# A change to a kernel

A Trainium2 kernel in raw Bass. Each change is traced through the code before it is run; then its result is given, and at the end why.

## The inputs

From the reference program:

~~~python
kernel_name = 'mk_gnn_preln_d1_gnn_r32_729cb2'
~~~

The reference program's inputs, by name, type and shape:

~~~text
x: float32 [3125, 160]
src: int32 [50000]
dst: int32 [50000]
edge_attr_4: float32 [50000, 4]
node_vec1: float32 [3125, 1]
L0_gnn_wm000: float32 [64, 1, 64]
L0_gnn_wm011: float32 [64, 1, 32]
L0_gnn_wm101: float32 [32, 1, 32]
L0_gnn_wm110: float32 [32, 1, 64]
L0_gnn_lm0: float32 [64, 64]
L0_gnn_lm1: float32 [32, 32]
L0_gnn_wu000: float32 [64, 64, 64]
L0_gnn_wu011: float32 [64, 32, 32]
L0_gnn_wu101: float32 [32, 64, 32]
L0_gnn_wu110: float32 [32, 32, 64]
L0_gnn_lu0: float32 [64, 64]
L0_gnn_lu1: float32 [32, 32]
~~~

## The kernel

This version passes the check below. Parts that the changes do not touch are left out, as marked.

~~~python
from contextlib import ExitStack
import numpy as np
import concourse.bass as bass
from concourse import mybir
def gnn_layer(nc, x, src, dst, edge_attr, wm000, wm011, wm101, wm110, lm0, lm1,
              wu000, wu011, wu101, wu110, lu0, lu1, out):
    f32, i32 = mybir.dt.float32, mybir.dt.int32
    ALU, ACT, AX = mybir.AluOpType, mybir.ActivationFunctionType, mybir.AxisListType
    N, D = x.shape
    E = src.shape[0]
    M0, M1 = lm0.shape[0], lm1.shape[0]
    V = 3 * M1
    P = 128
    NB = 25
    B = N // NB
    assert B * NB == N and B <= P and M0 + V == D
    EC = -(-E // P)
    TAIL = E - (P - 1) * EC
    assert 0 < TAIL <= EC
    SC = 17
    NSC = EC // SC
    assert NSC * SC == EC
    REC = 6
    GT = 2
    GE = GT * P
    NG = (E - NB) // GE + NB
    NSLOT = 8
    NPART = 4
    AHEAD = 3
    NT = NG * GT
    DUMP = P * NT
    NPAD = P * EC - E
    GH, GD, GR, GV = 0, D, 2 * D, 2 * D + 3 * M0
    GW = GV + M1
    HALF = GW // 2
    NCH = -(-GW // P)
    GREST = GW - (NCH - 1) * P
    MAGIC = 12582912.0
    FAN_M = M0 + M1
    FAN0 = M0 * M0 + M1 * M1
    FAN1 = 2 * M0 * M1
    C3 = 1.0 / np.sqrt(3.0)
    C0 = M0 * M0 // P
    C1 = M1 * M1 // P
    NC = C0 + C1
    TQ = 4
    HC = 16
    VA = M0 - 2 * HC
    NTC = NC - HC
    NQ = NTC // TQ
    assert 2 * M0 == P and NQ * TQ == NTC and VA % (2 * TQ) == 0
    h_dram = nc.dram_tensor("h_dram", (N, D), f32, kind="Internal").ap()
    t011_dram = nc.dram_tensor("t011_dram", (NB, B, M1 * M1), f32, kind="Internal").ap()
    h0t_dram = nc.dram_tensor("h0t_dram", (NB, M0, B), f32, kind="Internal").ap()
    rec_dram = nc.dram_tensor("rec_dram", (P * NT + NPAD, REC), f32, kind="Internal").ap()
    ctx = ExitStack()
    with ctx:
        def sb(name, shape, dt=f32):
            return ctx.enter_context(nc.sbuf_tensor(name, shape, dt))
        def sem(name):
            return ctx.enter_context(nc.semaphore(name))
        hx_sb = sb("hx_sb", [B, NB, D])
        G = sb("G", [P, NB, 2, HALF])
        ident = sb("ident", [P, P])
        Wm = sb("Wm", [P, NCH, D])
        W0 = sb("W0", [P, NC, M0])
        W101 = sb("W101", [M0, M1, M1])
        gblk_i = sb("gblk_i", [P, NG], i32)
        s = {n: sem(n) for n in (
            "nodes_loaded", "edges_loaded", "attrs_loaded", "zero_sent", "weights_loaded", "edge_memset",
            "consts_made", "weights_zeroed", "weights_scaled", "v", "counts_ready", "prefix_ready",
            "blocks_ready", "local_begun", "rows_ready", "h_ready", "h_stored", "var_ready", "std_ready", "scatters_begun", "staged0", "staged1",
            "scattered0", "scattered1", "G_zeroed")}
        hp = {n: sem(n) for n in (
            "h_staged", "h_transposed", "h_copied", "T011_ready", "T011_staged", "T011_stored",
            "linear_ready", "linear_added", "h0T_stored")}
        n_weights, loads, n_scaled = [], [], []
        EARLY = SC
        NEXT = 4 * SC
        HB = (NB + 1) // 2
        assert (NB + 1) * (NEXT - EARLY) <= HB * EC
        ZB = -(-NT * REC // GW)
        early = ExitStack()
        def eb(name, shape, dt=f32):
            return early.enter_context(nc.sbuf_tensor(name, shape, dt))
        h_sb = eb("h_sb", [B, NB, D])
        src_i = eb("src_i", [P, EC], i32)
        dst_i = eb("dst_i", [P, EC], i32)
        ea = eb("ea", [P, EC, 4])
        src_f = eb("src_f", [P, EC])
# ... lines 91 to 110 left out
        big = early.enter_context(nc.sbuf_tensor("one_hot_blocks", [P, NB + 1, EC], f32))
        scan = early.enter_context(nc.sbuf_tensor("running_places", [P, HB, EC], f32))
        tst = scan[0:B, :, :].rearrange("p b t -> p (b t)")[:, 0:M1 * M1]
        cps_bank = early.enter_context(nc.psum_tensor("count_prefix", [P, 512], f32))
        cps = cps_bank[:, 0:2 * (NB + 1)].rearrange("p (i b) -> p i b", i=2)
        psH = early.enter_context(nc.psum_tensor("psH", [P, 512], f32))
        psL = early.enter_context(nc.psum_tensor("psL", [P, 512], f32))
        psT0 = early.enter_context(nc.psum_tensor("psT0", [P, 2, 512], f32))
        with early, nc.Block() as block:
            @block.sync
            def _(sp):
# ... lines 122 to 138 left out
                def rows(r0, n, c0, w):
                    done = 0
                    while done < n:
                        c, p = divmod(r0 + done, P)
                        m = min(n - done, P - p)
                        sp.dma_start(Wm[p:p + m, c, c0:c0 + w.shape[1]], w[done:done + m, :]).then_inc(wl, 16)
                        done += m
                        loads.append(1)
# ... lines 147 to 167 left out
                sp.dma_start(h_dram.rearrange("(b p) f -> p b f", p=B), h_sb[:, :, :]).then_inc(s["h_stored"], 16)
                sp.sem_inc(hp["h0T_stored"], 16)
                sp.sem_inc(hp["T011_stored"], 16)
                with sp.Fori(0, NB) as b:
                    sp.wait_ge(hp["h_copied"], 2 * b + 2)
# ... lines 173 to 181 left out
            def _(pool):
                pool.memset(src_i[96:P, TAIL:EC], N).then_inc(s["edge_memset"], 1)
                pool.memset(dst_i[96:P, TAIL:EC], 0).then_inc(s["edge_memset"], 1)
                pool.memset(ea[96:P, TAIL:EC, :], 0.0).then_inc(s["edge_memset"], 1)
                pool.wait_ge(s["edge_memset"], 3)
                pool.memset(G[:, 0:ZB, :, :], 0.0).then_inc(s["consts_made"], 1)
                pool.memset(ones[:, :], 1.0).then_inc(s["consts_made"], 1)
                pool.memset(lower[:, :], 0.0).then_inc(s["consts_made"], 1)
                pool.memset(ident[:, :], 0.0).then_inc(s["consts_made"], 1)
                pool.wait_ge(s["consts_made"], 4)
                pool.affine_select(out=lower[:, :], in_=lower[:, :], compare_op=ALU.is_ge, fill=1.0,
                                   base=0, pattern=[[-1, P]], channel_multiplier=1).then_inc(s["consts_made"], 1)
                pool.affine_select(out=ident[:, :], in_=ident[:, :], compare_op=ALU.not_equal, fill=1.0,
                                   base=0, pattern=[[-1, P]], channel_multiplier=1).then_inc(s["consts_made"], 1)
                pool.iota(gidx[:, :], pattern=[[1, NG]], base=0, channel_multiplier=0,
                          allow_small_or_imprecise_dtypes=True).then_inc(s["consts_made"], 1)
                pool.wait_ge(s["consts_made"], 7)
                pool.memset(Wm[:, :, :], 0.0).then_inc(s["weights_zeroed"], 1)
                pool.memset(L1[:, :], 0.0).then_inc(s["weights_zeroed"], 1)
                pool.memset(G[:, ZB:NB, :, :], 0.0).then_inc(s["G_zeroed"], 1)
                pool.wait_ge(s["zero_sent"], 16)
                def step(t, slot):
                    pool.wait_ge(s[f"staged{slot}"], 4 * (t // 2 + 1))
                    for j in range(SC):
                        pool.indirect_dma_start(rec_dram, bass.IndirectOffsetOnAxis(ap=stage_row[:, slot, j:j + 1], axis=0),
                                                stage[:, slot, j, :], None).then_inc(s[f"scattered{slot}"], 16)
                with pool.Fori(0, NSC // 2) as i:
                    for slot in range(2):
                        pool.wait_ge(s[f"staged{slot}"], 4 * i + 4)
                        pool.sem_inc(s["scatters_begun"], 1)
                        for j in range(SC):
                            pool.indirect_dma_start(
                                rec_dram, bass.IndirectOffsetOnAxis(ap=stage_row[:, slot, j:j + 1], axis=0),
                                stage[:, slot, j, :], None).then_inc(s[f"scattered{slot}"], 16)
                for t in range(NSC // 2 * 2, NSC):
                    step(t, t % 2)
                pool.wait_ge(s["scattered0"], 16 * SC * ((NSC + 1) // 2))
                pool.wait_ge(s["scattered1"], 16 * SC * (NSC // 2))
            @block.scalar
            def _(act):
                act.wait_ge(s["blocks_ready"], 1)
                act.activation(local[:, :], blk[:, :], ACT.Copy, scale=-float(B), bias=1.0).then_inc(s["local_begun"], 1)
                act.wait_ge(s["attrs_loaded"], 32)
                act.wait_ge(s["edges_loaded"], 64)
                act.wait_ge(s["rows_ready"], 1)
                def step(c0, slot, value):
                    act.wait_ge(s[f"scattered{slot}"], value) if value is not None else None
                    cols = bass.ds(c0, SC)
                    act.activation(stage_row[:, slot, :], row_f[:, cols], ACT.Copy).then_inc(s[f"staged{slot}"], 1)
                    act.activation(stage[:, slot, :, 0], local[:, cols], ACT.Copy).then_inc(s[f"staged{slot}"], 1)
                    act.activation(stage[:, slot, :, 1].bitcast(i32), dst_i[:, cols], ACT.Copy
                                   ).then_inc(s[f"staged{slot}"], 1)
                    act.activation(stage[:, slot, :, 2:6], ea[:, cols, :], ACT.Copy).then_inc(s[f"staged{slot}"], 1)
                step(0, 0, None)
                act.wait_ge(s["rows_ready"], 2)
                step(SC, 1, None)
                step(2 * SC, 0, 16 * SC)
                step(3 * SC, 1, 16 * SC)
                act.wait_ge(s["var_ready"], 1)
                act.activation(mv[:, 3, :], mv[:, 1, :], ACT.Sqrt).then_inc(s["std_ready"], 1)
                act.wait_ge(s["weights_loaded"], 16 * n_weights[0])
                ws = s["weights_scaled"]
                n_scaled.append(0)
                def scaled(ap, c):
                    n_scaled[0] += 1
                    act.activation(ap, ap, ACT.Copy, scale=float(c)).then_inc(ws, 1)
                def scaled_rows(r0, n, c0, w, c):
                    done = 0
                    while done < n:
                        q, p = divmod(r0 + done, P)
                        m = min(n - done, P - p, P if p == 0 else 2 * M1 if p == 2 * M1 else M1)
                        scaled(Wm[p:p + m, q, c0:c0 + w], c)
                        done += m
                scaled_rows(GH, M0, 0, M0, 1 / np.sqrt(M0))
                scaled_rows(GD, M0, 0, M0, 1 / np.sqrt(FAN_M))
                scaled_rows(GV, M1, 0, M0, C3 / np.sqrt(FAN_M))
                for k in range(3):
                    scaled_rows(GH + M0 + k * M1, M1, M0 + k * M1, M1, 1 / np.sqrt(M1))
                    scaled_rows(GD + M0 + k * M1, M1, M0 + k * M1, M1, 1 / np.sqrt(FAN_M))
                    scaled_rows(GR + k * M0, M0, M0 + k * M1, M1, 1 / np.sqrt(FAN_M))
                scaled(W0[:, 0:C0, :], 1 / np.sqrt(FAN0))
                scaled(W0[:, C0:NC, :], C3 / np.sqrt(FAN0))
                scaled(W011[:, :, :], 1 / np.sqrt(FAN1))
                scaled(W101[:, :, :], 1 / np.sqrt(FAN1))
                scaled(L0[:, :], 1 / np.sqrt(M0))
                scaled(L1[:, :], 1 / np.sqrt(M1))
                act.wait_ge(s["rows_ready"], 3)
                with act.Fori(2, NSC // 2) as i:
                    for slot in range(2):
                        step(i * (2 * SC) + slot * SC, slot, i * (16 * SC))
                for t in range(NSC // 2 * 2, NSC):
                    step(t * SC, t % 2, 16 * SC * (t // 2))
            @block.tensor
            def _(pe):
                pe.wait_ge(s["consts_made"], 7)
                pe.wait_ge(s["counts_ready"], 1)
                pe.matmul(cps[:, 0, :], lower[:, :], cnt[:, :], start=True, stop=True)
                pe.matmul(cps[:, 1, :], ones[:, :], cnt[:, :], start=True, stop=True).then_inc(s["prefix_ready"], 1)
                pe.wait_ge(s["weights_scaled"], n_scaled[0])
                idn = ident[0:B, 0:B]
                with pe.Fori(0, NB) as b:
                    pe.wait_ge(hp["h_staged"], b + 1)
                    pe.transpose(psH[0:V, B:2 * B], hst[:, M0:D], idn)
                    pe.transpose(psH[0:M0, 0:B], hst[:, 0:M0], idn).then_inc(hp["h_transposed"], 1)
                    pe.wait_ge(hp["h_copied"], 2 * b + 2)
                    pe.wait_ge(hp["T011_staged"], b + 1)
                    for i in range(2):
                        last = pe.matmul(psT0[0:B, i, :], h0T[:, :],
                                         W011[:, i * 16:(i + 1) * 16, :].rearrange("p v w -> p (v w)"),
                                         start=True, stop=True)
                    last.then_inc(hp["T011_ready"], 1)
                    pe.wait_ge(hp["linear_added"], 2 * b + 2)
                    pe.matmul(psL[0:B, M0:D], h1T[:, :], L1[:, :], start=True, stop=True)
                    pe.matmul(psL[0:B, 0:M0], h0T[:, :], L0[:, :], start=True, stop=True
                              ).then_inc(hp["linear_ready"], 1)
            @block.vector
            def _(dve):
                n = [0]
                def link(ins):
                    n[0] += 1
                    ins.then_inc(s["v"], 1)
                    dve.wait_ge(s["v"], n[0])
                dve.wait_ge(s["edges_loaded"], 64)
                link(dve.tensor_copy(src_f[:, :], src_i[:, :]))
                link(dve.tensor_scalar(t1[:, :], src_f[:, :], 1.0 / B, 0.5 / B - 0.5, ALU.mult, ALU.add))
                link(dve.tensor_scalar(t2[:, :], t1[:, :], MAGIC, None, ALU.add))
                link(dve.tensor_scalar(blk[:, :], t2[:, :], -MAGIC, None, ALU.add))
                dve.sem_inc(s["blocks_ready"], 1)
                for b in range(NB + 1):
                    ins = dve.tensor_scalar(big[:, b, :], blk[:, :], float(b), 0.0, ALU.is_equal, ALU.add,
# ... lines 312 to 314 left out
                dve.wait_ge(s["v"], n[0])
                dve.sem_inc(s["counts_ready"], 1)
                dve.wait_ge(s["local_begun"], 1)
                link(dve.tensor_tensor(local[:, :], src_f[:, :], local[:, :], ALU.add))
                dve.wait_ge(s["prefix_ready"], 1)
                ceil0, ceil1, ngr, incl, first, base = (small[:, i, :] for i in range(6))
                link(dve.tensor_scalar(ceil0, cps[:, 1, :], 1.0 / GE, 0.5 - 0.5 / GE, ALU.mult, ALU.add))
                link(dve.tensor_scalar(ceil1, ceil0, MAGIC, None, ALU.add))
                link(dve.tensor_scalar(ngr, ceil1, -MAGIC, None, ALU.add))
# ... lines 324 to 326 left out
                link(dve.memset(first[:, NB:NB + 1], float(NG)))
                link(dve.scalar_tensor_tensor(base, first, float(GE), cps[:, 0, :], ALU.mult, ALU.add))
                def rank_columns(c0, c1, held):
                    w, cs = c1 - c0, slice(c0, c1)
                    places = scan[:, :, :].rearrange("p b t -> p (b t)")[:, 0:held * w].rearrange(
                        "p (b t) -> p b t", b=held)
                    for b0 in range(0, NB + 1, held):
                        for b in range(b0, b0 + held):
                            start = base if c0 == 0 else carry
                            ins = dve.tensor_tensor_scan(places[:, b - b0, :], big[:, b, cs], big[:, b, cs],
                                                         start[:, b:b + 1], ALU.add, ALU.bypass)
# ... lines 338 to 340 left out
                        if c1 < EC:
                            link(dve.tensor_copy(carry[:, b0:b0 + held], places[:, :, w - 1]))
                        link(dve.tensor_tensor(big[:, b0:b0 + held, cs], big[:, b0:b0 + held, cs], places, ALU.mult))
                    link(dve.tensor_reduce(t2[:, cs], big[:, :, cs].rearrange("p b t -> p t b"), AX.X, ALU.add))
                    link(dve.tensor_scalar(src_f[:, cs], t2[:, cs], -1.0, None, ALU.add))
                    link(dve.tensor_scalar(t1[:, cs], src_f[:, cs], 1.0 / P, 0.5 / P - 0.5, ALU.mult, ALU.add))
                    link(dve.tensor_scalar(t2[:, cs], t1[:, cs], MAGIC, None, ALU.add))
                    link(dve.tensor_scalar(t1[:, cs], t2[:, cs], -MAGIC, None, ALU.add))
                    link(dve.scalar_tensor_tensor(t2[:, cs], t1[:, cs], -float(P), src_f[:, cs],
                                                  ALU.mult, ALU.add))
                    link(dve.scalar_tensor_tensor(row_f[:, cs], t2[:, cs], float(NT), t1[:, cs], ALU.mult, ALU.add))
                    link(dve.tensor_scalar(t1[:, cs], blk[:, cs], float(NB), None, ALU.is_equal))
                    link(dve.tensor_scalar(t2[:, cs], src_f[:, cs], float(DUMP - NG * GE), None, ALU.add))
                    link(dve.tensor_tensor(t2[:, cs], t2[:, cs], row_f[:, cs], ALU.subtract))
                    link(dve.tensor_tensor(t2[:, cs], t2[:, cs], t1[:, cs], ALU.mult))
                    link(dve.tensor_tensor(row_f[:, cs], row_f[:, cs], t2[:, cs], ALU.add))
                    dve.sem_inc(s["rows_ready"], 1)
                rank_columns(0, EARLY, NB + 1)
                rank_columns(EARLY, NEXT, NB + 1)
# ... lines 360 to 364 left out
                def each(a):
                    return a.unsqueeze(2).broadcast_to([B, NB, D])
                link(dve.tensor_reduce(mv[:, 0, :], xv, AX.X, ALU.add))
                link(dve.tensor_scalar(mv[:, 0, :], mv[:, 0, :], 1.0 / D, None, ALU.mult))
                link(dve.tensor_tensor(xc, xv, each(mv[:, 0, :]), ALU.subtract))
                link(dve.tensor_tensor(sq, xc, xc, ALU.mult))
                link(dve.tensor_reduce(mv[:, 1, :], sq, AX.X, ALU.add))
                link(dve.tensor_scalar(mv[:, 1, :], mv[:, 1, :], 1.0 / D, 1e-5, ALU.mult, ALU.add))
                dve.sem_inc(s["var_ready"], 1)
                dve.wait_ge(s["std_ready"], 1)
                link(dve.reciprocal(mv[:, 2, :], mv[:, 3, :]))
                link(dve.tensor_tensor(sq, xc, each(mv[:, 2, :]), ALU.mult))
                link(dve.tensor_scalar(xc, sq, 0.0, None, ALU.max))
                dve.tensor_copy(h_sb[:, :, 0:M0], xc[:, :, 0:M0]).then_inc(s["h_ready"], 1)
# ... lines 379 to 381 left out
                gview = big[:, :, :].rearrange("p b t -> p (b t)")[:, 0:NB * NG].rearrange("p (b g) -> p g b", b=NB)
                link(dve.tensor_tensor(gview, gidx[:, :].unsqueeze(2).broadcast_to([P, NG, NB]),
                                       incl[:, None, 0:NB].broadcast_to([P, NG, NB]), ALU.is_ge))
                link(dve.tensor_reduce(gidx[:, :], gview, AX.X, ALU.add))
                link(dve.tensor_scalar(gblk_i[:, :], gidx[:, :], float(NB - 1), None, ALU.min))
                dve.sem_inc(hp["T011_staged"], 1)
                dve.sem_inc(hp["linear_added"], 2)
                dve.wait_ge(s["h_ready"], 2)
                with dve.Fori(0, NB) as b:
# ... lines 391 to 406 left out
        rec = sums.enter_context(nc.sbuf_tensor("rec", [P, NSLOT, GT, REC], f32))
        Z = sums.enter_context(nc.sbuf_tensor("Z", [P, NSLOT, GT, GW], f32))
        O = sums.enter_context(nc.sbuf_tensor("O", [P, NSLOT, GT, B], f32))
        rv = sums.enter_context(nc.sbuf_tensor("rv", [P, 2, GT, 3, M1], f32))
        nodes = sums.enter_context(nc.sbuf_tensor("node_numbers", [P, B], f32))
        gp = sums.enter_context(nc.psum_tensor("G_part", [P, NPART, 2, 512], f32))
# ... lines 413 to 417 left out
        LOOPS, LEFT = divmod(NG, NSLOT)
        assert LEFT >= AHEAD and NSLOT % NPART == 0
        rec_rows = rec_dram[0:P * NT, :].rearrange("(p t) c -> p t c", p=P)
        def groups(eng, body):
            with eng.Fori(0, LOOPS) as i:
                for slot in range(NSLOT):
                    body(i * NSLOT + slot, i, slot)
            for slot in range(LEFT):
                body(LOOPS * NSLOT + slot, LOOPS, slot)
        with sums, nc.Block() as block:
            @block.sync
            def _(sp):
                def load(g, turn, slot):
                    sp.wait_ge(q["G_part_ready"], g + 1)
                    sp.dma_start(rec[:, slot, :, :], rec_rows[:, bass.ds(g * GT, GT), :]).then_inc(rec_in[slot], 16)
                groups(sp, load)
            @block.gpsimd
            def _(pool):
                pool.iota(nodes[:, :], pattern=[[1, B]], base=1, channel_multiplier=0,
                          allow_small_or_imprecise_dtypes=True).then_inc(q["numbers_made"], 1)
                def gather(g, turn, slot):
                    pool.wait_ge(q["G_part_ready"], g + 1)
                    pool.wait_ge(rec_in[slot], turn * 16 + 16)
                    pool.sem_inc(q["gathers_begun"], 1)
                    for j in range(GT):
                        pool.indirect_dma_start(
                            Z[:, slot, j, 0:D], None, h_dram,
                            bass.IndirectOffsetOnAxis(ap=rec[:, slot, j, 1:2].bitcast(i32), axis=0)
                        ).then_inc(gathered[slot], 16)
                groups(pool, gather)
            @block.scalar
            def _(act):
                def scale_rows(g, turn, slot):
                    act.wait_ge(gathered[slot], turn * (16 * GT) + 16 * GT)
                    for j in range(GT):
                        act.activation(Z[:, slot, j, GD:GD + D], Z[:, slot, j, GH:GH + D], ACT.Copy,
                                       scale=rec[:, slot, j, 5:6]).then_inc(q["edge_products"], 1)
                        for k in range(1, 3):
                            lo = GR + k * M0
                            act.activation(Z[:, slot, j, lo:lo + M0], Z[:, slot, j, GH:GH + M0], ACT.Copy,
                                           scale=rec[:, slot, j, 2 + k:3 + k]).then_inc(q["edge_products"], 1)
                groups(act, scale_rows)
            @block.tensor
            def _(pe):
                pe.sem_inc(q["G_part_ready"], NSLOT)
                def product(g, turn, slot):
                    pe.wait_ge(q["products"], 3 * g + 3)
                    pe.wait_ge(q["edge_products"], 3 * GT * g + 3 * GT)
                    pe.wait_ge(q["G_added"], g + 1)
                    for j in range(GT):
                        for i in range(2):
                            last = pe.matmul(gp[0:B, slot % NPART, i, 0:HALF], O[:, slot, j, :],
                                             Z[:, slot, j, i * HALF:(i + 1) * HALF], start=j == 0, stop=j == GT - 1)
                    last.then_inc(q["G_part_ready"], 1)
                groups(pe, product)
            @block.vector
            def _(dve):
                dve.sem_inc(q["G_added"], NPART)
                dve.wait_ge(q["numbers_made"], 1)
                def add(g, slot, at):
                    dve.wait_ge(q["G_part_ready"], g + 1 + NSLOT)
                    dve.wait_ge(q["G_added"], g + NPART)
                    dve.tensor_tensor(G[0:B, bass.ds(at, 1), :, :], G[0:B, bass.ds(at, 1), :, :],
                                      gp[0:B, slot % NPART:slot % NPART + 1, :, 0:HALF], ALU.add).then_inc(q["G_added"], 1)
                def products(g, turn, slot):
                    c = rec[:, slot, :, :]
                    zs = Z[:, slot, :, :]
                    h = slot % 2
                    dve.wait_ge(rec_in[slot], turn * 16 + 16)
                    dve.wait_ge(q["G_part_ready"], g + 1)
                    dve.tensor_tensor(O[:, slot, :, :], nodes[:, None, :].broadcast_to([P, GT, B]),
                                      c[:, :, 0:1].broadcast_to([P, GT, B]), ALU.is_equal).then_inc(q["products"], 1)
                    dve.wait_ge(gathered[slot], turn * (16 * GT) + 16 * GT)
                    dve.tensor_tensor(rv[:, h, :, :, :], zs[:, :, M0:D].rearrange("p j (k u) -> p j k u", k=3),
                                      c[:, :, 2:5].unsqueeze(3).broadcast_to([P, GT, 3, M1]), ALU.mult
                                      ).then_inc(q["rv_step"], 1)
                    dve.tensor_tensor(zs[:, :, GR:GR + M0], zs[:, :, 0:M0], c[:, :, 2:3].broadcast_to([P, GT, M0]),
                                      ALU.mult).then_inc(q["products"], 1)
                    dve.wait_ge(q["rv_step"], g + 1)
                    dve.tensor_reduce(zs[:, :, GV:GW], rv[:, h, :, :, :].rearrange("p j k u -> p j u k"), AX.X, ALU.add
                                      ).then_inc(q["products"], 1)
                def block_numbers(g0, n):
                    return nc.values_load_multi_w_load_instructions(
                        gblk_i[0:1, bass.ds(g0, n)], engines=[mybir.EngineType.DVE], min_val=0, max_val=NB - 1)[1]
                for g in range(AHEAD):
                    products(g, 0, g)
                with dve.Fori(0, LOOPS) as i:
                    at = block_numbers(i * NSLOT, NSLOT)
                    for slot in range(NSLOT):
                        g = i * NSLOT + slot
                        products(g + AHEAD, i + (slot + AHEAD) // NSLOT, (slot + AHEAD) % NSLOT)
                        add(g, slot, at[slot])
                at = block_numbers(LOOPS * NSLOT, LEFT)
                for slot in range(LEFT):
                    if slot + AHEAD < LEFT:
                        products(LOOPS * NSLOT + slot + AHEAD, LOOPS, slot + AHEAD)
                    add(LOOPS * NSLOT + slot, slot, at[slot])
        up = ExitStack()
        def ub(name, shape):
            return up.enter_context(nc.sbuf_tensor(name, shape, f32))
        Gs = ub("Gs", [B, 2, GW])
        hs = ub("hs", [B, 2, D])
        GT_ = ub("GT", [P, 2, NCH, B])
        a_sb = ub("agg", [B, 2, D])
        a00 = ub("a00", [B, 2, 2, M0])
        a0T = ub("a0T", [P, 2, B])
        hb = ub("hb", [P, HC, B])
        pairsT = ub("pairsT", [P, 2, HC, B])
        t011 = ub("t011", [B, 2, M1, M1])
        pairs = ub("pairs", [B, 2, NTC * P])
        q3 = ub("q3", [B, 3, M1 * M1])
        PT = ub("PT", [P, 2, TQ, B])
        sumT = ub("sumT", [P, 2, B])
        fold = ub("fold", [P, M0])
        prod = ub("prod", [B, 3, 2, M1, M1])
        vsum = ub("vsum", [B, 2, 3, M1])
        res = ub("res", [B, 2, D])
        psA = up.enter_context(nc.psum_tensor("psA", [P, 2, 512], f32))
        psO = up.enter_context(nc.psum_tensor("psO", [P, 2, 512], f32))
        psT = up.enter_context(nc.psum_tensor("psT", [P, 2, 512], f32))
        psP = up.enter_context(nc.psum_tensor("psP", [P, 2, 512], f32))
        u = {n: sem(n) for n in (
            "block_staged", "preparing", "prepared", "T101_ready", "T101_used", "products_by_vector",
            "products_by_pool", "vsum_ready", "pairs_by_vector", "pairs_by_pool", "pairs_by_scalar", "pool_step",
            "chunks_transposed", "chunks_copied", "chunks_summed", "res_ready", "res_stored",
            "hb_in", "loads_begun", "fold_made", "sums_copied", "out0_ready")}
        NPREP = 5
        out_v = out.rearrange("(b p) f -> p b f", p=B)
        PREP_AT = (0, 1, 2)
        T_AT = 3
        VP = 16
        stored = [sem("stored0"), sem("stored1")]
        t011_in = [sem("t011_in0"), sem("t011_in1")]
        hs_in = [sem("hs_in0"), sem("hs_in1")]
        def pipelined(eng, step):
            loops = (NB - 2) // 2
            with eng.Fori(0, loops) as i:
                for slot in range(2):
                    step(i * 2 + slot, slot, i * 2 + slot + 1)
            for b in range(2 * loops, NB):
                step(b, b % 2, b + 1 if b + 1 < NB else None)
        def from_second(eng, step):
            step(0, 0)
            loops = (NB - 2) // 2
            with eng.Fori(0, loops) as i:
                for n in range(2):
                    step(i * 2 + n + 1, 1 - n)
            for b in range(2 * loops + 1, NB):
                step(b, b % 2)
        def pairs_free(b):
            return 1 if isinstance(b, int) and b == 0 else b * NQ - NQ + 2
        def vectors(a, slot):
            return a[:, slot, M0:D].rearrange("p (k u) -> p k u", k=3)
        with up, nc.Block() as block:
            @block.scalar
            def _(act):
                act.sem_inc(u["chunks_copied"], 2)
                act.sem_inc(u["prepared"], 1)
                def stage(b, slot):
                    act.activation(Gs[:, slot, :], G[0:B, bass.ds(b, 1), :, :].rearrange("p b i f -> p (b i f)"),
                                   ACT.Copy).then_inc(u["block_staged"], 1)
                def prepare(b, slot, part):
                    act.wait_ge(u["preparing"], 3 * b + 1 + part)
                    def copy(dst, of):
                        act.activation(dst, of, ACT.Copy).then_inc(u["prepared"], 1)
                    if part == 0:
                        copy(GT_[:, slot, 0:4, :], psA[:, 0, 0:4 * B].rearrange("p (c n) -> p c n", c=4))
                        copy(GT_[0:GREST, slot, 4, :], psA[0:GREST, 1, 0:B])
                    elif part == 1:
                        copy(a_sb[:, slot, :], psA[0:B, 0, 0:D])
                        copy(a00[:, slot, :, :], psA[0:B, 0, None, 0:M0].broadcast_to([B, 2, M0]))
                    else:
                        copy(a0T[:, slot, :], psA[:, 1, 0:B])
                def pair(b, slot, r):
                    row = 2 * HC + r
                    act.activation(pairs[:, slot, r * M0:(r + 1) * M0], a_sb[:, slot, 0:M0], ACT.Copy,
                                   scale=hs[:, slot, row:row + 1]).then_inc(u["pairs_by_scalar"], 1)
                def all_pairs(b, slot, rows):
                    act.wait_ge(u["prepared"], NPREP * b + 4)
                    act.wait_ge(hs_in[slot], (b - slot) * 8 + 16)
                    for r in rows:
                        pair(b, slot, r)
                def step(b, slot, nxt):
                    for c in range(NQ):
                        act.wait_ge(u["chunks_transposed"], b * NQ + c + 1)
                        act.wait_ge(u["chunks_summed"], b * NQ + c + 1)
                        act.activation(PT[:, c % 2, :, :], psP[:, c % 2, 0:TQ * B].rearrange("p (c n) -> p c n", c=TQ),
                                       ACT.Copy).then_inc(u["chunks_copied"], 1)
                        if nxt is not None:
                            if c in PREP_AT:
                                prepare(nxt, 1 - slot, PREP_AT.index(c))
                            if c > 0:
                                all_pairs(nxt, 1 - slot, range(VA * (c - 1) // (NQ - 1), VA * c // (NQ - 1)))
                    if not isinstance(b, int) or b + 2 < NB:
                        stage(b + 2, slot)
                    act.wait_ge(u["chunks_summed"], b * NQ + NQ + 2)
                    act.activation(sumT[:, slot, :], psO[:, slot, 0:B], ACT.Copy).then_inc(u["sums_copied"], 1)
                for i in range(2):
                    half = slice(i * M0, (i + 1) * M0)
                    act.activation(fold[half, :], ident[half, half], ACT.Copy).then_inc(u["fold_made"], 1)
                stage(0, 0)
                for part in range(3):
                    prepare(0, 0, part)
                all_pairs(0, 0, range(VA))
                stage(1, 1)
                pipelined(act, step)
            @block.tensor
            def _(pe):
                pe.sem_inc(u["chunks_summed"], 2)
                idn = ident[0:B, 0:B]
                def prepare(b, slot, part):
                    if part == 0:
                        pe.wait_ge(u["block_staged"], b + 1)
                        pe.wait_ge(u["prepared"], NPREP * b + 1)
                        for c in range(4):
                            pe.transpose(psA[:, 0, c * B:(c + 1) * B], Gs[:, slot, c * P:(c + 1) * P], idn)
                        last = pe.transpose(psA[0:GREST, 1, 0:B], Gs[:, slot, 4 * P:GW], idn)
                    elif part == 1:
                        pe.wait_ge(u["prepared"], NPREP * b + 3)
                        for c in range(NCH):
                            k = P if c < NCH - 1 else GREST
                            last = pe.matmul(psA[0:B, 0, 0:D], GT_[0:k, slot, c, :], Wm[0:k, c, :],
                                             start=c == 0, stop=c == NCH - 1)
                    else:
                        pe.wait_ge(u["prepared"], NPREP * b + 5)
                        last = pe.transpose(psA[:, 1, 0:B], a00[:, slot, :, :].rearrange("p i v -> p (i v)"), idn)
                    last.then_inc(u["preparing"], 1)
                def first_products(b, slot):
                    pe.wait_ge(u["T101_used"], b + 1)
                    pe.wait_ge(u["prepared"], NPREP * b + 6)
                    for i in range(2):
                        last = pe.matmul(psT[0:B, i, :], a0T[0:M0, slot, :],
                                         W101[:, i * 16:(i + 1) * 16, :].rearrange("p u w -> p (u w)"),
                                         start=True, stop=True)
                    last.then_inc(u["T101_ready"], 1)
                def fold_sums(b, slot):
                    pe.wait_ge(u["sums_copied"], b + 1)
                    pe.matmul(psO[0:B, slot, P:P + M0], sumT[:, slot, :], fold[:, :], start=True, stop=True
                              ).then_inc(u["out0_ready"], 1)
                def step(b, slot):
                    nxt = b + 1 if not isinstance(b, int) or b + 1 < NB else None
                    pe.wait_ge(u["pairs_by_vector"], b + 1)
                    pe.wait_ge(u["res_ready"], 2 * b + 1)
                    chunks = iter(range(NC))
                    def sum_chunk(pairs_T, ch):
                        turn = next(chunks)
                        half = slice(turn % 2 * M0, (turn % 2 + 1) * M0)
                        return pe.matmul(psO[half, slot, 0:B], W0[:, ch, :], pairs_T,
                                         start=turn < 2, stop=turn >= NC - 2)
                    for c in range(NQ + 1):
                        if c < NQ:
                            pe.wait_ge(u["chunks_copied"], b * NQ + c + 1)
                            if 2 * TQ * c < VA:
                                pe.wait_ge(u["pairs_by_scalar"], VA * b + 2 * TQ * (c + 1))
                            else:
                                pe.wait_ge(u["pairs_by_pool"], b + 2)
                            for m in range(TQ):
                                ch = c * TQ + m
                                last = pe.transpose(psP[:, c % 2, m * B:(m + 1) * B],
                                                    pairs[:, slot, ch * P:(ch + 1) * P], idn)
                            last.then_inc(u["chunks_transposed"], 1)
                        if nxt is not None and c in PREP_AT:
                            prepare(nxt, 1 - slot, PREP_AT.index(c))
                        if nxt is not None and c == T_AT:
                            first_products(nxt, 1 - slot)
                        for ch in range(HC * c // (NQ + 1), HC * (c + 1) // (NQ + 1)):
                            sum_chunk(pairsT[:, slot, ch, :], ch)
                        if c == 1 and (not isinstance(b, int) or b > 0):
                            fold_sums(b - 1, 1 - slot)
                        if c > 0:
                            pe.wait_ge(u["chunks_copied"], b * NQ + c + 2)
                            for m in range(TQ):
                                last = sum_chunk(PT[:, (c - 1) % 2, m, :], HC + (c - 1) * TQ + m)
                            last.then_inc(u["chunks_summed"], 1)
                for part in range(3):
                    prepare(0, 0, part)
                first_products(0, 0)
                pe.wait_ge(u["fold_made"], 2)
                from_second(pe, step)
                fold_sums(NB - 1, (NB - 1) % 2)
            @block.gpsimd
            def _(pool):
                pool.sem_inc(u["pairs_by_pool"], 1)
                def make_pairs(b, slot):
                    pool.wait_ge(u["prepared"], NPREP * b + 4)
                    pool.wait_ge(hs_in[slot], (b - slot) * 8 + 16)
                    pool.wait_ge(u["chunks_summed"], pairs_free(b))
                    pool.wait_ge(u["pairs_by_pool"], b + 1)
                    a, h = a_sb[:, slot, :], hs[:, slot, :]
                    for k in range(3):
                        lo = M0 + k * M1
                        pool.tensor_tensor(q3[:, k, :].rearrange("p (u v) -> p u v", v=M1),
                                           h[:, lo:lo + M1].unsqueeze(2).broadcast_to([B, M1, M1]),
                                           a[:, None, lo:lo + M1].broadcast_to([B, M1, M1]), ALU.mult
                                           ).then_inc(u["pool_step"], 1)
                    pool.wait_ge(u["pool_step"], 4 * b + 3)
                    pool.tensor_tensor(q3[:, 0, :], q3[:, 0, :], q3[:, 1, :], ALU.add).then_inc(u["pool_step"], 1)
                    pool.wait_ge(u["pool_step"], 4 * b + 4)
                    pool.tensor_tensor(pairs[:, slot, VA * M0:NTC * P], q3[:, 0, :], q3[:, 2, :], ALU.add
                                       ).then_inc(u["pairs_by_pool"], 1)
                def products(b, slot):
                    pool.wait_ge(t011_in[slot], (b - slot) * 8 + 16)
                    pool.wait_ge(u["vsum_ready"], b + 1)
                    pool.tensor_tensor(prod[:, :, 0, 0:VP, :], t011[:, slot, None, 0:VP, :].broadcast_to([B, 3, VP, M1]),
                                       vectors(a_sb, slot)[:, :, 0:VP].unsqueeze(3).broadcast_to([B, 3, VP, M1]),
                                       ALU.mult).then_inc(u["products_by_pool"], 1)
                def step(b, slot, nxt):
                    products(b, slot)
                    if nxt is not None:
                        make_pairs(nxt, 1 - slot)
                make_pairs(0, 0)
                pipelined(pool, step)
            @block.vector
            def _(dve):
                dve.sem_inc(u["T101_used"], 1)
                dve.sem_inc(u["res_ready"], 4)
                dve.sem_inc(u["vsum_ready"], 1)
                def make_pairs(b, slot):
                    dve.wait_ge(u["prepared"], NPREP * b + 6)
                    dve.wait_ge(u["hb_in"], b * 32 + 32)
                    dve.wait_ge(u["chunks_summed"], pairs_free(b))
                    dve.tensor_tensor(pairsT[:, slot, :, :], hb[:, :, :], a0T[:, slot, None, :].broadcast_to([P, HC, B]),
                                      ALU.mult).then_inc(u["pairs_by_vector"], 1)
                def second_products(b, slot):
                    dve.wait_ge(u["T101_ready"], b + 1)
                    dve.wait_ge(hs_in[slot], (b - slot) * 8 + 16)
                    dve.wait_ge(u["vsum_ready"], b + 1)
                    dve.tensor_tensor(
                        prod[:, :, 1, :, :],
                        psT[0:B, :, :].rearrange("p i (c w) -> p (i c) w", w=M1)[:, None, :, :].broadcast_to([B, 3, M1, M1]),
                        vectors(hs, slot).unsqueeze(3).broadcast_to([B, 3, M1, M1]), ALU.mult
                    ).then_inc(u["T101_used"], 1)
                    dve.wait_ge(t011_in[slot], (b - slot) * 8 + 16)
                    n = M1 - VP
                    dve.tensor_tensor(prod[:, :, 0, VP:M1, :], t011[:, slot, None, VP:M1, :].broadcast_to([B, 3, n, M1]),
                                      vectors(a_sb, slot)[:, :, VP:M1].unsqueeze(3).broadcast_to([B, 3, n, M1]),
                                      ALU.mult).then_inc(u["products_by_vector"], 1)
                def vector_sums(b, slot):
                    dve.wait_ge(u["T101_used"], b + 2)
                    dve.wait_ge(u["products_by_vector"], b + 1)
                    dve.wait_ge(u["products_by_pool"], b + 1)
                    dve.tensor_reduce(vsum[:, slot, :, :], prod[:, :, :, :, :].rearrange("p k i c w -> p k w (i c)"),
                                      AX.X, ALU.add).then_inc(u["vsum_ready"], 1)
                def finish(b, slot):
                    at = bass.ds(b, 1)
                    dve.wait_ge(u["out0_ready"], b + 1)
                    dve.wait_ge(u["res_stored"], b + 1)
                    dve.wait_ge(u["vsum_ready"], b + 2)
                    dve.tensor_tensor(res[:, slot, None, 0:M0], psO[0:B, slot, None, P:P + M0], hx_sb[:, at, 0:M0], ALU.add
                                      ).then_inc(u["res_ready"], 1)
                    dve.tensor_tensor(res[:, slot, None, M0:D].rearrange("p b (u k) -> p b u k", k=3),
                                      vsum[:, slot, :, :].rearrange("p k u -> p u k")[:, None, :, :],
                                      hx_sb[:, at, M0:D].rearrange("p b (u k) -> p b u k", k=3), ALU.add
                                      ).then_inc(u["res_ready"], 1)
                def step(b, slot):
                    second_products(b, slot)
                    vector_sums(b, slot)
                    if not isinstance(b, int) or b > 0:
                        finish(b - 1, 1 - slot)
                    if not isinstance(b, int) or b + 1 < NB:
                        make_pairs(b + 1, 1 - slot)
                make_pairs(0, 0)
                from_second(dve, step)
                finish(NB - 1, (NB - 1) % 2)
            @block.sync
            def _(sp):
                sp.sem_inc(u["res_stored"], 2)
                def load_hb(b):
                    for i in range(2):
                        rows = h0t_dram[bass.ds(b, 1), i * HC:(i + 1) * HC, :].rearrange("b u n -> b (u n)")
                        sp.dma_start(hb[i * M0:(i + 1) * M0, :, :].rearrange("p u n -> p (u n)")[:, None, :],
                                     rows[None, :, :].broadcast_to([M0, 1, HC * B])).then_inc(u["hb_in"], 16)
                def load(b, slot):
                    sp.dma_start(hs[:, slot, None, :], h_dram.rearrange("(b p) f -> p b f", p=B)[:, bass.ds(b, 1), :]
                                 ).then_inc(hs_in[slot], 16)
                    sp.dma_start(t011[:, slot, :, :].rearrange("p v w -> p (v w)")[:, None, :],
                                 t011_dram[bass.ds(b, 1), :, :].rearrange("b p f -> p b f")
                                 ).then_inc(t011_in[slot], 16)
                def step(b, slot, nxt):
                    if not isinstance(b, int) or b + 2 < NB:
                        sp.wait_ge(u["pairs_by_vector"], b + 2)
                        sp.sem_inc(u["loads_begun"], 1)
                        load_hb(b + 2)
                        sp.wait_ge(u["pairs_by_scalar"], b * VA + VA)
                        sp.sem_inc(u["loads_begun"], 1)
                        sp.wait_ge(u["pairs_by_pool"], b + 2)
                        sp.sem_inc(u["loads_begun"], 1)
                        sp.wait_ge(u["T101_used"], b + 2)
                        sp.sem_inc(u["loads_begun"], 1)
                        sp.wait_ge(u["products_by_pool"], b + 1)
                        sp.wait_ge(u["products_by_vector"], b + 1)
                        sp.sem_inc(u["loads_begun"], 1)
                        load(b + 2, slot)
                    sp.wait_ge(u["res_ready"], 2 * b + 6)
                    sp.dma_start(out_v[:, bass.ds(b, 1), :], res[:, slot, None, :]).then_inc(stored[slot], 16)
                    sp.wait_ge(stored[slot], (b - slot) * 8 + 16)
                    sp.sem_inc(u["res_stored"], 1)
                load(0, 0)
                load_hb(0)
                load(1, 1)
                sp.wait_ge(u["pairs_by_vector"], 1)
                load_hb(1)
                pipelined(sp, step)
                sp.wait_ge(stored[0], 16 * ((NB + 1) // 2))
                sp.wait_ge(stored[1], 16 * (NB // 2))
_INS = ["x", "src", "dst", "edge_attr_4"] + ["L0_gnn_" + n for n in (
    "wm000", "wm011", "wm101", "wm110", "lm0", "lm1", "wu000", "wu011", "wu101", "wu110", "lu0", "lu1")]
def kernel(**inputs):
    import concourse.bacc as _bacc
    from concourse.bass_utils import run_bass_kernel_spmd as _run
    nc = _bacc.Bacc("TRN2", target_bir_lowering=False, num_devices=1)
    arrays, args = {}, []
    for name in _INS:
        a = np.ascontiguousarray(inputs[name])
        arrays[f"in_{name}"] = a
        args.append(nc.dram_tensor(f"in_{name}", a.shape, mybir.dt.from_np(a.dtype), kind="ExternalInput").ap())
    shape = arrays["in_x"].shape
    args.append(nc.dram_tensor("out", shape, mybir.dt.float32, kind="ExternalOutput").ap())
    gnn_layer(nc, *args)
    r = _run(nc, [arrays], core_ids=[0])
    return r.results[0]["out"]
~~~

## The check

Each version is built for the chip and then run in the instruction-level simulator with its race detector on. The run must end, and the outputs must be finite and agree with the reference within bounds. A version can fail by a data race, a semaphore race, a deadlock, NaN or inf, wrong values, a read of memory that it has not written, or a refusal by the build. The simulator fills memory that was never written with NaN and refuses most reads of bytes that still belong to an earlier tile.

## Change 1, to the kernel above

~~~diff
--- before.py
+++ after.py
@@ -538,13 +538,15 @@
         psP = up.enter_context(nc.psum_tensor("psP", [P, 2, 512], f32))
         u = {n: sem(n) for n in (
             "block_staged", "preparing", "prepared", "T101_ready", "T101_used", "products_by_vector",
-            "products_by_pool", "vsum_ready", "pairs_by_vector", "pairs_by_pool", "pairs_by_scalar", "pool_step",
+            "products_by_pool", "vsum_ready", "pairs_by_vector", "pairs_by_pool", "rows_paired", "pool_step",
             "chunks_transposed", "chunks_copied", "chunks_summed", "res_ready", "res_stored",
-            "hb_in", "loads_begun", "fold_made", "sums_copied", "out0_ready")}
+            "hb_in", "loads_begun", "fold_made", "sums_copied", "out0_ready",
+            "first_rows_paired")}
         NPREP = 5
         out_v = out.rearrange("(b p) f -> p b f", p=B)
         PREP_AT = (0, 1, 2)
         T_AT = 3
+        VF = 16
         VP = 16
         stored = [sem("stored0"), sem("stored1")]
         t011_in = [sem("t011_in0"), sem("t011_in1")]
@@ -591,7 +593,7 @@
                 def pair(b, slot, r):
                     row = 2 * HC + r
                     act.activation(pairs[:, slot, r * M0:(r + 1) * M0], a_sb[:, slot, 0:M0], ACT.Copy,
-                                   scale=hs[:, slot, row:row + 1]).then_inc(u["pairs_by_scalar"], 1)
+                                   scale=hs[:, slot, row:row + 1]).then_inc(u["rows_paired"], 1)
                 def all_pairs(b, slot, rows):
                     act.wait_ge(u["prepared"], NPREP * b + 4)
                     act.wait_ge(hs_in[slot], (b - slot) * 8 + 16)
@@ -618,7 +620,8 @@
                 stage(0, 0)
                 for part in range(3):
                     prepare(0, 0, part)
-                all_pairs(0, 0, range(VA))
+                all_pairs(0, 0, range(VA - VF))
+                act.sem_inc(u["rows_paired"], VF)
                 stage(1, 1)
                 pipelined(act, step)
             @block.tensor
@@ -667,8 +670,10 @@
                     for c in range(NQ + 1):
                         if c < NQ:
                             pe.wait_ge(u["chunks_copied"], b * NQ + c + 1)
-                            if 2 * TQ * c < VA:
-                                pe.wait_ge(u["pairs_by_scalar"], VA * b + 2 * TQ * (c + 1))
+                            if isinstance(b, int) and b == 0 and VA - VF < 2 * TQ * (c + 1) <= VA:
+                                pe.wait_ge(u["first_rows_paired"], 1)
+                            elif 2 * TQ * c < VA:
+                                pe.wait_ge(u["rows_paired"], VA * b + 2 * TQ * (c + 1))
                             else:
                                 pe.wait_ge(u["pairs_by_pool"], b + 2)
                             for m in range(TQ):
@@ -771,12 +776,19 @@
                                       ).then_inc(u["res_ready"], 1)
                 def step(b, slot):
                     second_products(b, slot)
+                    if isinstance(b, int) and b == NB - 1:
+                        finish(b - 1, 1 - slot)
+                        vector_sums(b, slot)
+                        return
                     vector_sums(b, slot)
                     if not isinstance(b, int) or b > 0:
                         finish(b - 1, 1 - slot)
-                    if not isinstance(b, int) or b + 1 < NB:
-                        make_pairs(b + 1, 1 - slot)
+                    make_pairs(b + 1, 1 - slot)
                 make_pairs(0, 0)
+                dve.wait_ge(hs_in[0], 16)
+                dve.tensor_tensor(pairs[:, 0, (VA - VF) * M0:VA * M0].rearrange("p (u v) -> p u v", v=M0),
+                                  hs[:, 0, M0 - VF:M0].unsqueeze(2).broadcast_to([B, VF, M0]),
+                                  a_sb[:, 0, None, 0:M0].broadcast_to([B, VF, M0]), ALU.mult).then_inc(u["first_rows_paired"], 1)
                 from_second(dve, step)
                 finish(NB - 1, (NB - 1) % 2)
             @block.sync
@@ -798,7 +810,7 @@
                         sp.wait_ge(u["pairs_by_vector"], b + 2)
                         sp.sem_inc(u["loads_begun"], 1)
                         load_hb(b + 2)
-                        sp.wait_ge(u["pairs_by_scalar"], b * VA + VA)
+                        sp.wait_ge(u["rows_paired"], b * VA + VA)
                         sp.sem_inc(u["loads_begun"], 1)
                         sp.wait_ge(u["pairs_by_pool"], b + 2)
                         sp.sem_inc(u["loads_begun"], 1)
~~~

### Trace

Step 1. Hunks in order.
- Semaphore list: `pairs_by_scalar` becomes `rows_paired`; `first_rows_paired` is new; `VF = 16` is new.
- `pair`: each ACT activation increments `rows_paired` by 1.
- ACT prologue: `all_pairs(0, 0, range(VA - VF))`, then `act.sem_inc(u["rows_paired"], VF)`, then `stage(1, 1)`.
- PE step: for block 0 some chunks wait on `first_rows_paired`, others on `rows_paired`.
- DVE step: the last block runs `finish(b - 1)` before `vector_sums(b)`; `make_pairs` loses its condition. The DVE prologue gains a wait on `hs_in[0]` and a `tensor_tensor` into `pairs[:, 0, ...]`.
- SP: the wait is renamed.

Step 2. Constants. `2 * M0 == P` gives M0 = 64. Two 16-row W011 slices fill 512-wide banks, so M1 = 32, V = 96, D = 160. C0 = 32, C1 = 8, NC = 40, NTC = 24, NQ = 6, VA = 64 - 32 = 32, NB = 25, and VA - VF = 16. The assertions are untouched. One more semaphore is added to the listed sets. No buffer grows.

Step 3. Operands of the new DVE write. The output is columns (VA - VF)*M0 = 1024 to 2048 of slot 0, viewed as [B, 16, 64]. Input one is `hs[:, 0, 48:64]` broadcast over v; input two is `a_sb[:, 0, 0:64]` broadcast over u. ACT used row = 2*HC + r, which for r = 16..31 is 48..63, so the values agree. All operands are f32 in SBUF starting at partition 0, the same quadrant, so the two-input quadrant hazard does not arise. ACT writes columns 0 to 1024 and the pool writes from `VA * M0` = 2048, so the three ranges are disjoint.

Step 4. Is the data there for that write? `make_pairs(0, 0)` on DVE first waits `prepared` >= 6, which is 1 initial plus five copies, so `a_sb` slot 0 is complete. `dve.wait_ge(hs_in[0], 16)` covers `load(0, 0)`; the next load on that semaphore is `load(2, 0)`, behind later waits. Both inputs are ready.

Step 5. Can `hs` slot 0 or `a_sb` slot 0 be overwritten too soon? `load(2, 0)` waits `T101_used` >= 2 and `products_by_vector` >= 1, increments of later DVE instructions. The Trainium skill's VectorE page says the DVE queue is strict FIFO and an op not held by a dependency starts after the pipe empties, though it warns about read-after-write; here the concern is a read finishing before a much later op completes. The `a_sb` rewrite for block 2 needs PE in step 1, behind `pairs_by_vector` >= 2, again a later DVE op. These close.

Step 6. PE waits for block 0, where `from_second` passes an int 0.
- c = 0: 2*TQ*(c+1) = 8, and 16 < 8 is false, so `rows_paired` >= 8.
- c = 1: 16 < 16 is false, so `rows_paired` >= 16.
- c = 2 and 3: 24 and 32 lie in (16, 32], so `first_rows_paired` >= 1, which matches DVE's rows 16..31.
- c = 4 and 5: `pairs_by_pool` >= 2.
For block 1 the first wait is 40, with 32 owed by block 0: 16 activations plus the 16 from `sem_inc`. The sum 40 needs all 32 and eight more. Block 24 starts at 768 + 8, also consistent.

Step 7. What may satisfy the waits of 8 and 16? Two kinds of increment reach `rows_paired` in the prologue: sixteen +1s on completion of activations, and one +16 from `act.sem_inc`. Between the last `pair` and the `sem_inc` there is no `act.wait_ge`. The Trainium skill's PSUM page states that sequencer-only instructions such as semaphore ops wait only for earlier engine instructions to be dispatched, not completed. ACT's queue is 8 deep, so when `sem_inc` executes, up to about eight activations, rows 8..15, can still be queued or in flight. The count can then be, for example, 8 + 16 = 24. PE's `rows_paired` >= 16 at c = 1 passes, and the transpose of chunks 4..7 reads `pairs[:, 0, 512:1024]`, rows 8..15, possibly unwritten. The wait of 8 can likewise be met by the +16 alone as far as any ordering goes.

Step 8. Does another wait on PE close that? Before c = 1 PE has waited on `fold_made` (issued by ACT before the pairs), `pairs_by_vector` >= 1 (DVE, needs `prepared` 6 and `hb_in`), `res_ready` >= 1 (initial 4), and `chunks_copied` >= 1 and 2, met by the initial `act.sem_inc(u["chunks_copied"], 2)`. `prepare(1, 1, 0)` between c = 0 and c = 1 waits `block_staged` >= 2, from `stage(1, 1)`. That activation is issued after the pairs in ACT's strict FIFO, and on completion it does cover rows 0..15 before c = 1. So the data at c = 1 is covered by `block_staged`, correcting part of step 7's consequence.

Step 9. At c = 0 no such cover exists. The wait is `rows_paired` >= 8 and it precedes `prepare(1, ...)`. With an eight-deep queue the first activations have usually finished when `sem_inc` fires, so rows 0..7 are likely in place, but the only thing ordering them is the semaphore whose value either the completions or the unordered +16 can supply. The wait is therefore still one that different increments can meet. The neighbouring code keeps such increments apart: `counts_ready` is preceded by `dve.wait_ge(s["v"], n[0])`, and the earlier initial credits are given before any other increment of their semaphore.

Step 10. Last block on DVE, b = 24. `second_products(24)`, then `finish(23, 1)` waits `vsum_ready` >= 25 (1 plus sums 0..23), `out0_ready` >= 24 and `res_stored` >= 24. `fold_sums(23)` runs at PE's c = 1 of step 24, which needs `pairs_by_vector` 25 from DVE's step 23 and `res_ready` >= 49 against 4 + 46 = 50. No cycle. `vector_sums(24)` needs `products_by_pool` 25; the pool waits `vsum_ready` >= 25, already met. SP's 2*23 + 6 = 52 equals 4 + 48. `make_pairs(b + 1)` runs for b up to 23 only, because of the return.

Step 11. Weighing. The new DVE operation and the reordered tail close. The `act.sem_inc` on a semaphore with sixteen completion increments outstanding, against PE's wait of 8, does not close. A race detector would be expected to report the semaphore before any wrong value appears, since the values are probably right by timing. A data race on `pairs` rows 0..7 is the second name for the same fault. A pass stays possible if the detector orders `sem_inc` behind ACT's earlier completions. The forecast is a semaphore race on `rows_paired`.

Verdict before the run: it fails with a semaphore race (chance of passing: 24 in 100).

### Result

The version failed with a semaphore race.

~~~text
SemaphoreRace: PE (I-2120) waits for semaphore $167 rows_paired >= 8, which can be met by Activation (I-1681) (incremented it to 1), Activation (I-1682) (incremented it to 2), Activation (I-1683) (incremented it to 3), Activation (I-1684) (incremented it to 4), Activation (I-1685) (incremented it to 5), Activation (I-1686) (incremented it to 6), Activation (I-1687) (incremented it to 7), Activation (I-1688) (incremented it to 8) and also by Activation (I-1697) (incremented it to 32): on hardware the wait may pass after either.
~~~

## Trying a fix

Step 7 found this fault. The message's >= 8 is block 0's wait at c = 0; I-1681 to I-1688 are the first eight pair completions, and I-1697, to 32, is `act.sem_inc(u["rows_paired"], VF)`. The repair orders that credit after all 16 completions: ACT waits for them first.

~~~diff
--- before.py
+++ after.py
@@ -622,4 +622,5 @@
                     prepare(0, 0, part)
                 all_pairs(0, 0, range(VA - VF))
+                act.wait_ge(u["rows_paired"], VA - VF)
                 act.sem_inc(u["rows_paired"], VF)
                 stage(1, 1)
~~~

The wait of 16 is met only by the sixteen pair completions, so the credit comes after every increment counted by PE's waits for 8 and 16. SP's wait for 32 then also covers those pairs. The counts stay 32 per block, and the new wait depends only on activations already issued, so no cycle appears. The remaining risk is a fault hidden by this one in the DVE's first product or reordered last block; both appear ordered. Chance of passing: 91 in 100.

The patched version passed the check.

The run confirms that the credit of 16, given after ACT waits for all sixteen pair completions, removes the semaphore race; the patched version was not run on a chip. The patch cures the fault. `stage(1, 1)` is now issued only after ACT's sixteen pairs of block 0 complete. The printed lines show no second place to mend. The DVE write and the reordered tail passed with it.

## Why change 1 failed

The Trainium skill's PSUM page decides: a sequencer instruction such as `sem_inc` waits for earlier engine instructions only to be dispatched, so, with no wait for their completion and no drain before it, its increment is no completion signal. Before the change only activations counted on `pairs_by_scalar`.

Harm on a chip is unclear (not run). With 16 pairs and an 8-deep queue, about the first eight are finished, exactly those c = 0 reads; whether the eighth can be in flight depends on how the queue counts the executing instruction.

The trace in hindsight. The forecast was right, and by the real cause: steps 7 and 9 decided it. Step 5 has false words: "an op not held by a dependency starts after the pipe empties". The VectorE page says that a next op that is not held starts earlier. The strict FIFO queue that step 5 credits to that page is stated on the TensorE and PSUM pages instead. The closing there still holds through the later completions that `load(2, 0)` and the `a_sb` rewrite wait for. Step 8's cover for c = 1, `block_staged` >= 2 from `stage(1, 1)`, is right by the code. The result settles the doubt in step 11 whether the detector orders `sem_inc` behind ACT's completions: it does not.

To carry over. When a change adds a plain `sem_inc` credit to a semaphore that engine instructions also raise on completion, check whether a consumer's lower wait can be met with the credit in place of a completion that it counts. The credit is safe when it is ordered after that wait, or after the completions that the wait counts. A wait for those completions just before the credit gives the second order.
